# A change to a kernel

A Trainium2 kernel in raw Bass. Each change is traced through the code before it is run; then its result is given, and at the end why.

## The inputs

The reference program's inputs, by name, type and shape:

~~~text
L0_attn_hidden_states: float32 [8, 256, 256]
L0_attn_Wq: float32 [2048, 256]
L0_attn_Wk: float32 [2048, 256]
L0_attn_Wv: float32 [2048, 256]
L0_attn_Wg: float32 [2048, 256]
L0_attn_Wo: float32 [256, 2048]
L0_attn_Ws1: float32 [16, 256]
L0_attn_Ws2: float32 [1024, 16]
L0_attn_bs2: float32 [1024]
L0_attn_g_norm_weight: float32 [128]
L0_ffn_gate_W_packed: int32 [2048, 128]
L0_ffn_gate_scales: float32 [2048, 8]
L0_ffn_up_W_packed: int32 [2048, 128]
L0_ffn_up_scales: float32 [2048, 8]
L0_ffn_down_W_packed: int32 [256, 1024]
L0_ffn_down_scales: float32 [256, 64]
~~~

## The kernel

This version passes the check below. Parts that the changes do not touch are left out, as marked.

~~~python
from contextlib import ExitStack
import numpy as np
import concourse.bass as bass
from concourse import mybir
F32 = mybir.dt.float32
F32R = mybir.dt.float32r
F16 = mybir.dt.float16
I32 = mybir.dt.int32
ALU = mybir.AluOpType
ACT = mybir.ActivationFunctionType
AX_X = mybir.AxisListType.X
P = 128
B, T, D = 8, 256, 256
H, DK, DV, M = 16, 128, 128, 64
RANK = 16
MLP = 2048
HP = H // 2
BP = B // 2
TOK = 2 * T
KT = D // P
NT = TOK // P
NF = MLP // HP
EPS = 1e-5
CLAMP = 32.0
SCALE = DK ** -0.5
GELU_A, GELU_C = 0.044715, 0.7978845608028654
STEPS = HP * BP
GROUP = 32
SLOT_K = 3 * GROUP
W_VG, W_QK, W_GU, W_OD = range(4)
def build(nc, x, w_qkvg, w_packed, w_scaled, w_slot, w_slot1, g_norm, rope_tab, out):
    with ExitStack() as ctx:
        def sb(name, shape, dt=F32):
            return ctx.enter_context(nc.sbuf_tensor(name, shape, dt))
        def sem(name):
            return ctx.enter_context(nc.semaphore(name))
        acc = sb("acc", [P, BP * NT, D])
# ... lines 38 to 42 left out
        wod = [sb(f"wod_{s}", [P, 4, D], F32R) for s in ("hi", "lo")]
# ... lines 44 to 54 left out
        ident = sb("ident", [P, P])
# ... lines 56 to 63 left out
        G = [sb(f"G{i}", [P, NT * 256]) for i in range(2)]
        th = [sb(f"th{i}", [P, 256]) for i in range(2)]
        At = [sb(f"At{i}", [P, 3, P]) for i in range(4)]
        Wt = [sb(f"Wt{i}", [P, 3, P]) for i in range(4)]
# ... lines 68 to 70 left out
        og = sb("og", [P, NT * 256])
        ogT = [[sb(f"ogT_{s}{h}", [P, TOK], F32R) for h in range(2)] for s in ("hi", "lo")]
        inter = [[sb(f"inter_{s}{e}", [P, TOK], F32R) for e in range(2)] for s in ("hi", "lo")]
# ... lines 74 to 77 left out
        rs = sb("rs", [P, 8])
        rs2 = sb("rs2", [P, 8])
        ms = sb("ms", [P, 8])
        msn = sb("msn", [P, 8])
        mse = sb("mse", [P, 8])
        rstd = sb("rstd", [P, 8])
        scal = sb("scal", [P, 8])
        mhalf = sb("mhalf", [P, 8])
        bns = sb("bns", [P, NT, 6])
        mv = sb("mv", [P, NT, 2])
        bank = [ctx.enter_context(nc.psum_tensor(f"bank{i}", [P, 512], F32)) for i in range(8)]
        pj = bank[0:4]
        sc = bank[4:6]
        rg = bank[6:8]
        x_in = [sem(f"x_in{i}") for i in range(BP)]
        raw_in, packed_in, scaled_in, ws2_in = sem("raw_in"), sem("packed_in"), sem("scaled_in"), sem("ws2_in")
        ws1_in, const_in, out_sent = sem("ws1_in"), sem("const_in"), sem("out_sent")
        A_full, S_full, W_full, E_full = sem("A_full"), sem("S_full"), sem("W_full"), sem("E_full")
        ok_full, K_full, pT_full, o_full, ogT_full, out_full = (
            sem("ok_full"), sem("K_full"), sem("pT_full"), sem("o_full"), sem("ogT_full"), sem("out_full"))
# ... lines 98 to 101 left out
        A_off, W_off, v_ready, gtanh, p_ready, osq_done = (
            sem("A_off"), sem("W_off"), sem("v_ready"), sem("gtanh"), sem("p_ready"), sem("osq_done"))
# ... lines 104 to 106 left out
        A_diag, W_diag, G_ready, okz_done, mx_done = (
            sem("A_diag"), sem("W_diag"), sem("G_ready"), sem("okz_done"), sem("mx_done"))
        rs_done, rs2_done, ms_done, msn_done, mse_done, scal_done = (
            sem("rs_done"), sem("rs2_done"), sem("ms_done"), sem("msn_done"),
            sem("mse_done"), sem("scal_done"))
        og_done, ogT_lo, acc_done, qe_ready = sem("og_done"), sem("ogT_lo"), sem("acc_done"), sem("qe_ready")
        ff_arg, ff_gelu, inter_done = sem("ff_arg"), sem("ff_gelu"), sem("inter_done")
        cos_done, sin_done, clip_done, scan_done, enz_ready = (
            sem("cos_done"), sem("sin_done"), sem("clip_done"), sem("scan_done"), sem("enz_ready"))
        code_step = sem("code_step")
        ws2_lo, h1_lo = sem("ws2_lo"), sem("h1_lo")
        bn_done, mv_done, var_done, xn_done, xl_done = (
            sem("bn_done"), sem("mv_done"), sem("var_done"), sem("xn_done"), sem("xl_done"))
        mlp_w, down_w = sem("mlp_w"), sem("down_w")
        roped, inter_lo, pow_done, w_lo = (
            sem("roped"), sem("inter_lo"), sem("pow_done"), sem("w_lo"))
        const_set, consts, ws1_lo, xpow_done = sem("const_set"), sem("consts"), sem("ws1_lo"), sem("xpow_done")
        x_rows = x.rearrange("b (n p) d -> p (b n) d", p=P)
        out_rows = out.rearrange("b (n p) d -> p (b n) d", p=P)
        raw_k = raw[:, :].rearrange("p (k n) -> p k n", k=KT)
        mlp_raw = raw[:, 0:1024].rearrange("p (k n) -> p k n", k=KT)
        od_raw = raw[:, 1024:2048]
        xn = [og[:, :].rearrange("p (n d) -> p n d", n=NT), G[1][:, :].rearrange("p (n d) -> p n d", n=NT),
              vS[1][:, :, :], og[:, :].rearrange("p (n d) -> p n d", n=NT)]
        ws1 = osq[:, 0:KT * P].rearrange("p (k n) -> p k n", k=KT)
        ws1_s = [ogT[s][0][:, 0:KT * P].rearrange("p (k n) -> p k n", k=KT) for s in range(2)]
        xhl = (xh, xl)
        def wait(eng, s, value):
            if not isinstance(value, int) or value > 0:
                eng.wait_ge(s, value)
        def tokens(bp, tile=None):
            return slice(bp * TOK, (bp + 1) * TOK) if tile is None else slice(
                bp * TOK + tile * P, bp * TOK + (tile + 1) * P)
        def each_stage(eng, stage):
            for hp in range(HP):
                for bp in range(BP):
                    stage(hp, bp, hp == bp == 0, hp == HP - 1 and bp == BP - 1)
        def three(pe, dst, stat, mov, start, stop):
            pe.matmul(dst, stat[0], mov[0], start=start, stop=False)
            pe.matmul(dst, stat[0], mov[1], start=False, stop=False)
            return pe.matmul(dst, stat[1], mov[0], start=False, stop=stop)
        block = ctx.enter_context(nc.Block())
        @block.sync
        def _(sp):
            for bp in range(BP):
                sp.dma_start(acc[:, bp * NT:(bp + 1) * NT, :],
                             x_rows[:, bp * NT:(bp + 1) * NT, :]).then_inc(x_in[bp], 16)
                if bp == 0:
                    sp.dma_start(ws1, w_slot1).then_inc(ws1_in, 16)
                    sp.dma_start(raw[:, :], w_qkvg[0]).then_inc(raw_in, 16)
                    sp.dma_start(ws2_raw[:, :], w_slot[0]).then_inc(ws2_in, 16)
                    sp.dma_start(rope[:, :, :], rope_tab).then_inc(const_in, 16)
                    sp.dma_start(gn[:, :], g_norm).then_inc(const_in, 16)
                if bp == 1:
                    sp.dma_start(packed[:, :], w_packed[0]).then_inc(packed_in, 16)
                    sp.dma_start(scaled[:, :], w_scaled[0]).then_inc(scaled_in, 16)
            for hp in range(HP - 1):
                sp.wait_ge(w_lo, 4 * hp + 4)
                sp.wait_ge(ws2_lo, 4 * hp + 4)
                sp.dma_start(ws2_raw[:, :], w_slot[hp + 1]).then_inc(ws2_in, 16)
                sp.dma_start(raw[:, :], w_qkvg[hp + 1]).then_inc(raw_in, 16)
                sp.dma_start(packed[:, :], w_packed[hp + 1]).then_inc(packed_in, 16)
                sp.dma_start(scaled[:, :], w_scaled[hp + 1]).then_inc(scaled_in, 16)
            for bp in range(BP):
                sp.wait_ge(acc_done, 2 * ((HP - 1) * BP + bp + 1))
                sp.dma_start(out_rows[:, bp * NT:(bp + 1) * NT, :],
                             acc[:, bp * NT:(bp + 1) * NT, :]).then_inc(out_sent, 16)
            sp.wait_ge(out_sent, 16 * BP)
        @block.tensor
        def _(pe):
            def project_vg(n, bp, hp, i, free):
                if i == 0:
                    wait(pe, w_lo, 4 * hp + W_VG + 1)
                if free:
                    pe.wait_ge(ff_gelu if i % 2 == 0 else inter_done, 2 * (n - 1) + i // 2 + 1)
                for k in range(KT):
                    mm = three(pe, pj[i][:, :], [a[:, k, tokens(bp, i)] for a in xhl],
                               [w[:, k, :] for w in wvg], k == 0, k == KT - 1)
                mm.then_inc(vg_full, 1)
            def project_qk(n, bp, hp, i):
                if i == 0:
                    wait(pe, w_lo, 4 * hp + W_QK + 1)
                pe.wait_ge(G_ready, 4 * n + i + 1)
                for k in range(KT):
                    mm = three(pe, pj[i][:, :], [w[:, k, i * P:(i + 1) * P] for w in wqk],
                               [a[:, k, tokens(bp)] for a in xhl], k == 0, k == KT - 1)
                mm.then_inc(qk_full, 1)
            def mlp_up(st, bp, hp, i):
                if i == 0:
                    wait(pe, w_lo, 4 * hp + W_GU + 1)
                pe.wait_ge(cos_done, 4 * st + i + 1)
                col = (i % 2 * 2 + i // 2) * P
                for k in range(KT):
                    mm = three(pe, pj[i][:, :], [w[:, k, col:col + P] for w in wgu],
                               [a[:, k, tokens(bp)] for a in xhl], k == 0, k == KT - 1)
                mm.then_inc(ffn_full, 1)
            def slot_scores(n, bp, hp):
                if bp == 0:
                    pe.wait_ge(ws2_lo, 4 * hp + 4)
                pe.matmul(sc[0][:, :] if n is not None else sc[1][:, :],
                          ws2[:, :], h1[:, bp, :], start=True, stop=True).then_inc(S_full, 1)
            def slot_transpose(dst, src):
                for i in range(NT):
                    mm = pe.transpose(dst[:, i * P:(i + 1) * P], src[:, i * P:(i + 1) * P], ident[:, :])
                mm.then_inc(E_full, 1)
            def scores(st, bp, i, hp):
                h, b = i // 2, i % 2
# ... lines 214 to 219 left out
                pe.matmul(dst[:, T:T + P], qkT[:, 2 * h + 1, t0 + P:t0 + T], qkT[:, 2 * h, t0 + P:t0 + T],
                          start=True, stop=True).then_inc(A_full, 1)
            def slot_reads(st):
                pe.wait_ge(A_off, 4 * st + 4)
                pe.wait_ge(J_ready, st + 1)
                for b in range(2):
# ... lines 226 to 229 left out
                                  start=True, stop=False)
                    for dst, a, m in halves:
                        mm = pe.matmul(dst[:, c + P:c + T], esJ[:, 2 * b + 1, m], a[:, 2, :], start=False, stop=True)
                mm.then_inc(ok_full, 1)
            def slot_rows(st):
                pe.wait_ge(okz_done, st + 1)
                dst = sc[1]
                for i in range(NT):
                    mm = pe.transpose(dst[:, i * P:(i + 1) * P], okz[:, i * P:(i + 1) * P], ident[:, :])
                mm.then_inc(K_full, 1)
            def slot_weights(st, bp, b):
                t0 = b * T
                pair = [(sc[h], slice(h * M, (h + 1) * M)) for h in range(2)]
                for dst, g in pair:
                    pe.matmul(dst[:, 0:T], esT[bp % 2][g, t0:t0 + P], qe[g, t0:t0 + T], start=True, stop=True)
                for dst, g in pair:
                    mm = pe.matmul(dst[:, T:T + P], esT[bp % 2][g, t0 + P:t0 + T], qe[g, t0 + P:t0 + T],
                                   start=True, stop=True)
                mm.then_inc(W_full, 2)
            def values(st, bp, b):
                pe.wait_ge(W_off, 4 * st + 2 * b + 2)
                for h in range(2):
                    w = Wt[2 * b + h]
                    v0 = vS[bp % 2][:, 2 * b, h * DV:(h + 1) * DV]
                    v1 = vS[bp % 2][:, 2 * b + 1, h * DV:(h + 1) * DV]
                    c = h * DV
                    pe.matmul(rg[b][:, c:c + DV], w[:, 0, :], v0, start=True, stop=True)
                    c += 256
                    pe.matmul(rg[b][:, c:c + DV], w[:, 1, :], v0, start=True, stop=False)
                    mm = pe.matmul(rg[b][:, c:c + DV], w[:, 2, :], v1, start=False, stop=True)
                mm.then_inc(o_full, 1)
            def gated_transpose(done):
                pe.wait_ge(og_done, 2 * done)
                for h in range(2):
                    for i in range(NT):
                        mm = pe.transpose(rg[h][:, i * P:(i + 1) * P],
                                          og[:, i * 256 + h * DV:i * 256 + (h + 1) * DV], ident[:, :])
                    mm.then_inc(ogT_full, 1)
            def outputs(done, b, hp, free_okz):
                if b == 0:
                    pe.wait_ge(ogT_hi, 2 * done)
                    pe.wait_ge(ogT_lo, 2 * done)
                    pe.wait_ge(inter_lo, 2 * done)
                    wait(pe, w_lo, 4 * hp + W_OD + 1)
                elif free_okz is not None:
                    pe.wait_ge(okz_done, free_okz)
                for tt in range(2):
                    cols = slice((2 * b + tt) * P, (2 * b + tt + 1) * P)
                    for s in range(4):
                        src = ogT if s < 2 else inter
                        mm = three(pe, rg[1 - b][:, tt * D:(tt + 1) * D],
                                   [src[u][s % 2][:, cols] for u in range(2)],
                                   [w[:, s, :] for w in wod], s == 0, s == 3)
                mm.then_inc(out_full, 1)
            def transpose_x(bp):
                pe.wait_ge(xn_done, bp + 1)
                for k in range(KT):
                    if bp == 1:
                        pe.wait_ge(xh_done, k + 1)
                        pe.wait_ge(xl_done, k + 1)
                    if bp == 2 and k == 0:
                        pe.wait_ge(h1_done, 4)
                        pe.wait_ge(h1_lo, 2)
                    if bp == 2 and k == 1:
                        pe.wait_ge(h1_done, 4)
                        pe.wait_ge(h1_lo, 2)
                    if bp == 3 and k == 0:
                        pe.wait_ge(okz_done, 1)
                    if bp == 3 and k == 1:
                        pe.wait_ge(J_ready, 2)
                    for i in range(NT):
                        mm = pe.transpose(rg[k][:, i * P:(i + 1) * P], xn[bp][:, i, k::KT], ident[:, :])
                    mm.then_inc(xT_full, 1)
            def slot_inner(bp, dst):
                pe.wait_ge(xl_done, KT * (bp + 1))
                pe.wait_ge(xh_done, KT * (bp + 1))
                for k in range(KT):
                    mm = three(pe, dst[:, :], [w[:, k, :] for w in ws1_s],
                               [a[:, k, tokens(bp)] for a in xhl], k == 0, k == KT - 1)
                mm.then_inc(h1_full, 1)
            pe.wait_ge(consts, 1)
            transpose_x(0)
# ... lines 312 to 327 left out
            def stage(hp, bp, first, last):
# ... lines 329 to 375 left out
                else:
                    pe.wait_ge(acc_done, 2 * st - 1)
                for i in range(NT):
                    mm = pe.transpose(rg[1][:, i * P:(i + 1) * P], sm[:, i * P:(i + 1) * P], ident[:, :])
                mm.then_inc(pT_full, 1)
                if not last:
                    project_qk(st + 1, nbp, nhp, 0)
                    project_qk(st + 1, nbp, nhp, 1)
                pe.wait_ge(qe_ready, st + 1)
                if not last:
                    pe.wait_ge(es_ready, st + 2)
                    slot_transpose(rg[1], esT[nbp % 2])
                    pe.wait_ge(clip_done, st + 2)
                slot_weights(st, bp, 0)
                if not last:
                    project_qk(st + 1, nbp, nhp, 2)
                if first:
                    transpose_x(3)
                pe.wait_ge(W_off, 4 * st + 2)
                slot_weights(st, bp, 1)
                if not last:
                    project_qk(st + 1, nbp, nhp, 3)
                pe.wait_ge(v_ready, 4 * st + 4)
                if first:
                    slot_inner(3, rg[1])
                else:
                    pe.wait_ge(acc_done, 2 * st)
                values(st, bp, 0)
                if first:
                    pe.wait_ge(h1_done, 8)
                    pe.wait_ge(h1_lo, 4)
                elif not last:
                    pe.wait_ge(J_ready, st + 2)
                values(st, bp, 1)
            each_stage(pe, stage)
            gated_transpose(STEPS)
            outputs(STEPS, 0, HP - 1, None)
            outputs(STEPS, 1, HP - 1, None)
        @block.scalar
        def _(act):
            def split_hi(hp, which):
                if which == W_VG:
                    wait(act, vg_full, 16 * hp)
                    act.wait_ge(raw_in, 16 * hp + 16)
                    dst, src = wvg[0][:, :, :], raw_k[:, :, 512:1024]
                elif which == W_QK:
                    wait(act, qk_full, 16 * hp)
                    act.wait_ge(raw_in, 16 * hp + 16)
                    dst, src = wqk[0][:, :, :], raw_k[:, :, 0:512]
                elif which == W_GU:
                    wait(act, ffn_full, 16 * hp)
                    act.wait_ge(mlp_w, 2 * hp + 2)
                    dst, src = wgu[0][:, :, :], mlp_raw
                else:
                    wait(act, out_full, 8 * hp)
                    act.wait_ge(out_w, hp + 1)
                    act.wait_ge(down_w, 2 * hp + 2)
                    dst, src = wod[0][:, :, :].rearrange("p s c -> p (s c)"), od_raw
                act.activation(dst, src, ACT.Copy).then_inc(w_hi, 1)
            def prepare_scales(hp):
                act.wait_ge(scaled_in, 16 * hp + 16)
                act.activation(scaled[:, 0:512], scaled[:, 0:512], ACT.Copy, scale=2.0 ** 14)
                act.activation(scaled[:, 512:768], scaled[:, 512:768], ACT.Copy, scale=2.0 ** 13).then_inc(scales_set, 1)
            def prepare_out(hp):
                act.wait_ge(w_lo, 4 * hp + W_QK + 1)
                act.activation(od_raw[:, 0:512], scaled[:, 768:1280], ACT.Copy, scale=gn[:, 0:1]).then_inc(out_w, 1)
            def split_slot(hp):
                wait(act, S_full, BP * hp)
                act.wait_ge(ws2_in, 16 * hp + 16)
                act.activation(ws2[:, :], ws2_raw[:, :], ACT.Copy).then_inc(ws2_hi, 1)
            def copy_v(n, par, i):
                act.wait_ge(vg_full, 4 * n + i + 1)
                if i == 0:
                    wait(act, o_full, 2 * (n - 1))
                act.activation(vS[par][:, i, :], pj[i][:, 0:256], ACT.Copy).then_inc(v_ready, 1)
                wait(act, G_ready, 4 * n + i - 1)
                act.activation(th[i % 2][:, :], pj[i][:, 256:512], ACT.Tanh, scale=0.5).then_inc(gtanh, 1)
            def swap_halves(n, i):
                act.wait_ge(qk_full, 4 * n + i + 1)
                wait(act, roped, 4 * n + i - 1)
                act.activation(xs[i % 2][0:64, :], pj[i][64:128, :], ACT.Copy)
                act.activation(xs[i % 2][64:128, :], pj[i][0:64, :], ACT.Copy).then_inc(swapped, 1)
            def slot_exp(n, par):
                act.wait_ge(clip_done, n + 1)
                act.activation(esT[par][:, :], esT[par][:, :], ACT.Exp).then_inc(es_ready, 1)
            def copy_J(n, src):
                act.wait_ge(E_full, n + 1)
                wait(act, ok_full, n)
                act.activation(esJ[:, :, :].rearrange("p n m -> p (n m)"), src, ACT.Copy).then_inc(J_ready, 1)
            def softmax_exp(st):
                act.wait_ge(mx_done, st + 1)
                wait(act, pT_full, st)
                wait(act, rs_done, st)
                src = sc[1]
                for g in range(8):
                    c = slice(g * M, (g + 1) * M)
                    ins = act.activation(sm[:, c], src[:, c], ACT.Exp, bias=mx[:, g:g + 1], accum_out=ssum[:, g:g + 1])
                ins.then_inc(p_ready, 1)
            def off_diagonal(diag, done, dst, st, i, scale):
                act.wait_ge(diag, 4 * st + i + 1)
                act.activation(dst[i][:, 1, :], sc[i % 2][:, P:2 * P], ACT.Copy,
                               scale=scale).then_inc(done, 1)
            def square_o(st, b):
                act.wait_ge(o_full, 2 * st + b + 1)
                wait(act, ms_done, 2 * st + b)
                act.activation(osq[:, :], rg[b][:, :], ACT.Square).then_inc(osq_done, 1)
            def gated_hi(done, h):
                act.wait_ge(ogT_full, 2 * (done - 1) + h + 1)
                wait(act, out_full, 2 * (done - 1))
                act.activation(ogT[0][h][:, :], rg[h][:, :], ACT.Copy).then_inc(ogT_hi, 1)
            def gate_square(st, e):
                act.wait_ge(ffn_full, 4 * st + 2 * e + 1)
                wait(act, inter_done, 2 * (st - 1) + e + 1)
                act.activation(ffa[e][:, :], pj[2 * e][:, :], ACT.Square,
                               scale=GELU_A ** 0.5).then_inc(ff_sq, 1)
            def gate_tanh(st, e):
                act.wait_ge(ff_arg, 2 * st + e + 1)
                act.activation(ffb[e][:, :], ffb[e][:, :], ACT.Tanh, scale=GELU_C).then_inc(ff_tanh, 1)
            def hidden_hi(st, e):
                act.wait_ge(inter_done, 2 * st + e + 1)
                wait(act, out_full, 2 * st)
                act.activation(inter[0][e][:, :], ffb[e][:, :], ACT.Copy).then_inc(inter_hi, 1)
            def x_hi(bp):
                for k in range(KT):
                    act.wait_ge(xT_full, KT * bp + k + 1)
                    act.activation(xh[:, k, tokens(bp)], rg[k][:, :], ACT.Copy).then_inc(xh_done, 1)
            def inner_copy(bp, src):
                act.wait_ge(h1_full, bp + 1)
                for g in range(2):
                    rows = slice(g * GROUP, g * GROUP + RANK)
                    act.activation(h1[rows, bp, :], src[rows, :], ACT.Copy).then_inc(h1_done, 1)
            act.wait_ge(ws1_in, 16)
            for k in range(KT):
                ins = act.activation(ws1_s[0][:, k, :], ws1[:, k, :], ACT.Copy)
            ins.then_inc(ws1_hi, 1)
            act.wait_ge(const_set, 4)
            split_hi(0, W_VG)
# ... lines 513 to 522 left out
            act.wait_ge(const_in, 32)
            act.activation(gn[:, :], gn[:, :], ACT.Copy, scale=0.5).then_inc(gn_half, 1)
            act.wait_ge(gn_half, 1)
            prepare_out(0)
            x_hi(1)
            swap_halves(0, 0)
            swap_halves(0, 1)
            copy_J(0, sc[0][:, :])
            split_hi(0, W_GU)
            swap_halves(0, 2)
            inner_copy(1, rg[0])
            swap_halves(0, 3)
            def stage(hp, bp, first, last):
                st = 4 * hp + bp
                npar = (bp + 1) % 2
                a_args = (A_diag, A_off, At, st)
                w_args = (W_diag, W_off, Wt, st)
                more = hp < HP - 1
                off_diagonal(*a_args, 0, SCALE)
                off_diagonal(*a_args, 1, SCALE)
                gate_square(st, 0)
                gate_tanh(st, 0)
                if bp == 1:
                    split_hi(hp, W_OD)
                if bp == 3 and more:
                    split_hi(hp + 1, W_VG)
                off_diagonal(*a_args, 2, SCALE)
                off_diagonal(*a_args, 3, SCALE)
                gate_square(st, 1)
# ... lines 552 to 556 left out
                    slot_exp(st + 1, npar)
                if first:
                    x_hi(2)
                if not last:
                    copy_v(st + 1, npar, 0)
                    copy_v(st + 1, npar, 1)
                if first:
                    inner_copy(2, rg[1])
                if bp == 3 and more:
                    split_hi(hp + 1, W_QK)
                    prepare_scales(hp + 1)
                    prepare_out(hp + 1)
                softmax_exp(st)
                if not last:
                    copy_v(st + 1, npar, 2)
                    copy_v(st + 1, npar, 3)
                hidden_hi(st, 0)
                hidden_hi(st, 1)
                if not last:
                    swap_halves(st + 1, 0)
                    swap_halves(st + 1, 1)
                    copy_J(st + 1, rg[1][:, :])
                off_diagonal(*w_args, 0, 1.0)
                off_diagonal(*w_args, 1, 1.0)
                if bp == 3 and more:
                    split_hi(hp + 1, W_GU)
                if bp == 2 and more:
                    split_slot(hp + 1)
                if not last:
                    swap_halves(st + 1, 2)
                if first:
                    x_hi(3)
                off_diagonal(*w_args, 2, 1.0)
                off_diagonal(*w_args, 3, 1.0)
                if not last:
                    swap_halves(st + 1, 3)
                if first:
                    inner_copy(3, rg[1])
                square_o(st, 0)
                square_o(st, 1)
            each_stage(act, stage)
            gated_hi(STEPS, 0)
            gated_hi(STEPS, 1)
        @block.vector
        def _(dve):
            cos = rope[:, 0, :].unsqueeze(1).to_broadcast([P, 2, T])
            sin = rope[:, 1, :].unsqueeze(1).to_broadcast([P, 2, T])
            def two(ap):
                return ap.rearrange("p (b t) -> p b t", b=2)
            def diagonal(full, done, dst, st, i, mask, used):
                dve.wait_ge(full, 4 * st + i + 1)
                wait(dve, *used)
                src = sc[i % 2][:, 0:3 * P].rearrange("p (n t) -> p n t", n=3)
                dve.tensor_tensor(dst[i][:, 0:3:2, :], src[:, 0:3:2, :], mask[:, :, :], ALU.mult).then_inc(done, 1)
            def sum_squares(st, b):
                dve.wait_ge(osq_done, 2 * st + b + 1)
                wait(dve, msn_done, st)
                dve.tensor_reduce(ms[:, 4 * b:4 * b + 4], osq[:, :].rearrange("p (g d) -> p g d", g=4),
                                  AX_X, ALU.add).then_inc(ms_done, 1)
            def norm_arg(done):
                dve.wait_ge(ms_done, 2 * done)
                dve.wait_ge(rs2_done, done)
                wait(dve, mse_done, done - 1)
                dve.tensor_tensor(msn[:, :], ms[:, :], rs2[:, :], ALU.mult).then_inc(msn_done, 1)
                dve.wait_ge(msn_done, done)
                wait(dve, pow_done, done - 1)
                dve.tensor_scalar(mse[:, :], msn[:, :], 1.0 / DV, EPS, ALU.mult, ALU.add).then_inc(mse_done, 1)
            def gate_scale(done):
                dve.wait_ge(pow_done, done)
                wait(dve, og_done, 2 * (done - 1))
                dve.tensor_tensor(scal[:, :], rstd[:, :], rs[:, :], ALU.mult).then_inc(scal_done, 1)
                dve.wait_ge(scal_done, done)
                wait(dve, ogT_full, 2 * (done - 1))
            def gate_o(par, b):
                for q in range(4):
                    c = slice((4 * b + q) * P, (4 * b + q + 1) * P)
                    ins = dve.scalar_tensor_tensor(
                        out=og[:, c], in0=rg[b][:, q * P:(q + 1) * P], scalar=scal[:, 4 * b + q:4 * b + q + 1],
                        in1=G[par][:, c], op0=ALU.mult, op1=ALU.mult)
                ins.then_inc(og_done, 1)
            def gated_lo(done, h):
                dve.wait_ge(ogT_hi, 2 * (done - 1) + h + 1)
                wait(dve, out_full, 2 * (done - 1))
                dve.tensor_tensor(ogT[1][h][:, :], rg[h][:, :], ogT[0][h][:, :].bitcast(F32),
                                  ALU.subtract).then_inc(ogT_lo, 1)
            def clip(n, par, src):
                dve.wait_ge(S_full, n + 1)
                wait(dve, W_full, 4 * (n - 1))
                wait(dve, scan_done, 2 * (n - 1))
                dve.tensor_scalar(esT[par][:, :], src, CLAMP, -CLAMP, ALU.min, ALU.max).then_inc(clip_done, 1)
# ... lines 647 to 659 left out
            def invert(n, par, b):
                dve.wait_ge(scan_done, 2 * n + b + 1)
                c = slice(b * T, (b + 1) * T)
                dve.reciprocal(enzT[par][:, c], enzT[par][:, c]).then_inc(enz_ready, 1)
            def softmax_in(st, par):
                dve.wait_ge(ok_full, st + 1)
                dve.wait_ge(enz_ready, 2 * st + 2)
                wait(dve, K_full, st)
                dve.tensor_tensor(okz[:, :], rg[0][:, :], enzT[par][:, :], ALU.mult).then_inc(okz_done, 1)
            def softmax_max(st):
                dve.wait_ge(K_full, st + 1)
                wait(dve, p_ready, st)
                dve.tensor_reduce(mx[:, :], sc[1][:, :].rearrange("p (g m) -> p g m", m=M),
                                  AX_X, ALU.max, negate=True).then_inc(mx_done, 1)
# ... lines 674 to 680 left out
            def add_share(done, bp, b):
                dve.wait_ge(out_full, 2 * (done - 1) + b + 1)
                wait(dve, acc_done, 2 * (done - 1) + b)
                a = acc[:, bp * NT + 2 * b:bp * NT + 2 * b + 2, :].rearrange("p n c -> p (n c)")
                dve.tensor_tensor(a, rg[1 - b][:, :], a, ALU.add).then_inc(acc_done, 1)
            def gate_arg(st, e):
                dve.wait_ge(ff_sq, 2 * st + e + 1)
                wait(dve, inter_lo, 2 * (st - 1) + e + 1)
                dve.scalar_tensor_tensor(out=ffb[e][:, :], in0=ffa[e][:, :], scalar=1.0, in1=pj[2 * e][:, :],
                                         op0=ALU.add, op1=ALU.mult).then_inc(ff_arg, 1)
            def gate_gelu(st, e):
                dve.wait_ge(ff_tanh, 2 * st + e + 1)
                dve.scalar_tensor_tensor(out=ffa[e][:, :], in0=ffb[e][:, :], scalar=1.0, in1=pj[2 * e][:, :],
                                         op0=ALU.add, op1=ALU.mult).then_inc(ff_gelu, 1)
            def hidden(st, e):
                dve.wait_ge(ff_gelu, 2 * st + e + 1)
                dve.wait_ge(ffn_full, 4 * st + 2 * e + 2)
                dve.tensor_tensor(ffb[e][:, :], pj[2 * e + 1][:, :], ffa[e][:, :], ALU.mult).then_inc(inter_done, 1)
            def slot_query(st, par):
                dve.wait_ge(pT_full, st + 1)
                wait(dve, W_full, 4 * st)
                dve.tensor_tensor(qe[:, :], rg[1][:, :], enzT[par][:, :], ALU.mult).then_inc(qe_ready, 1)
            def rope_cos(n, i):
                dve.wait_ge(swapped, 4 * n + i + 1)
                wait(dve, roped, 4 * n + i - 1)
                dve.tensor_tensor(two(ra[i % 2][:, :]), two(pj[i][:, :]), cos, ALU.mult).then_inc(cos_done, 1)
            def rope_sin(n, i):
                dve.tensor_tensor(two(xs[i % 2][:, :]), two(xs[i % 2][:, :]), sin, ALU.mult).then_inc(sin_done, 1)
            def decode(hp, part):
                if part == 0:
                    dve.wait_ge(packed_in, 16 * hp + 16)
                    ins = dve.tensor_scalar(packed[:, :], packed[:, :], 0xFF, None, ALU.bitwise_and)
                else:
                    dve.wait_ge(code_step, 5 * hp + part)
                if part == 1:
                    ins = dve.scalar_tensor_tensor(out=codes[:, :], in0=packed[:, :], scalar=12, in1=packed[:, :],
                                                   op0=ALU.logical_shift_left, op1=ALU.bitwise_or)
                if part == 2:
                    ins = dve.tensor_scalar(packed[:, :], codes[:, :], 9, 0x0E000E00, ALU.logical_shift_left,
                                            ALU.bitwise_and)
                if part == 3:
                    ins = dve.tensor_scalar(codes[:, :], codes[:, :], 12, -0x7FFF8000, ALU.logical_shift_left,
                                            ALU.bitwise_and)
                if part == 4:
                    ins = dve.tensor_tensor(packed[:, :], packed[:, :], codes[:, :], ALU.bitwise_or)
                ins.then_inc(code_step, 1)
# ... lines 727 to 744 left out
            def x_lo(bp):
                for k in range(KT):
                    dve.wait_ge(xh_done, KT * bp + k + 1)
                    dve.tensor_tensor(xl[:, k, tokens(bp)], rg[k][:, :], xh[:, k, tokens(bp)].bitcast(F32),
                                      ALU.subtract).then_inc(xl_done, 1)
            def slot_lo(hp):
                rows = slice(GROUP, 2 * GROUP)
                dve.wait_ge(ws2_hi, hp + 1)
                dve.tensor_tensor(ws2[rows, :], ws2_raw[rows, :], ws2[rows, :].bitcast(F32),
                                   ALU.subtract).then_inc(ws2_lo, 4)
            def inner_lo(bp, src):
                dve.wait_ge(h1_done, 2 * bp + 2)
                dve.tensor_tensor(h1[2 * GROUP:2 * GROUP + RANK, bp, :], src[0:RANK, :],
                                  h1[0:RANK, bp, :].bitcast(F32), ALU.subtract).then_inc(h1_lo, 1)
            normalise(0)
            x_lo(0)
# ... lines 761 to 773 left out
            x_lo(1)
            cumulate(0, 0)
            dve.wait_ge(const_in, 32)
            for i in range(4):
                rope_cos(0, i)
                rope_sin(0, i)
                if i == 2:
                    inner_lo(1, rg[0])
            def stage(hp, bp, first, last):
                st = 4 * hp + bp
                par, npar, pbp = bp % 2, (bp + 1) % 2, (bp - 1) % BP
                more = hp < HP - 1
                a_args = (A_full, A_diag, At, st)
                w_args = (W_full, W_diag, Wt, st)
                if bp == 3 and more:
                    slot_lo(hp + 1)
                diagonal(*a_args, 0, mask_a, (ok_full, st))
                if not first:
                    sum_squares(st - 1, 1)
                diagonal(*a_args, 1, mask_a, (ok_full, st))
                if first:
                    invert(0, 0, 0)
                else:
                    norm_arg(st)
                gate_arg(st, 0)
                if first:
# ... lines 800 to 863 left out
                if not last:
                    rope_cos(st + 1, 2)
                    rope_sin(st + 1, 2)
                    rope_cos(st + 1, 3)
                    rope_sin(st + 1, 3)
                if first:
                    inner_lo(3, rg[1])
                sum_squares(st, 0)
                if bp == 1 and more:
                    decode(hp + 1, 1)
                if bp == 2 and more:
                    decode(hp + 1, 3)
            each_stage(dve, stage)
            sum_squares(STEPS - 1, 1)
            norm_arg(STEPS)
            gate_scale(STEPS)
            gate_o((BP - 1) % 2, 0)
            gate_o((BP - 1) % 2, 1)
            gated_lo(STEPS, 0)
            gated_lo(STEPS, 1)
            add_share(STEPS, BP - 1, 0)
            add_share(STEPS, BP - 1, 1)
        @block.gpsimd
        def _(pool):
            def split_lo(hp, which):
                pool.wait_ge(w_hi, 4 * hp + which + 1)
                if which == W_VG:
                    dst, src, hi = wvg[1][:, :, :], raw_k[:, :, 512:1024], wvg[0][:, :, :]
                elif which == W_QK:
                    dst, src, hi = wqk[1][:, :, :], raw_k[:, :, 0:512], wqk[0][:, :, :]
                elif which == W_GU:
                    dst, src, hi = wgu[1][:, :, :], mlp_raw, wgu[0][:, :, :]
                else:
                    dst, src, hi = (wod[1][:, :, :].rearrange("p s c -> p (s c)"), od_raw,
                                    wod[0][:, :, :].rearrange("p s c -> p (s c)"))
                pool.tensor_tensor(dst, src, hi.bitcast(F32), ALU.subtract).then_inc(w_lo, 1)
            def dequantise(hp, which):
                halves = packed[:, :].bitcast(F16).rearrange("p (n two) -> p n two", two=2)
                pool.wait_ge(code_step, 5 * hp + 5)
                pool.wait_ge(scales_set, hp + 1)
                if which == W_GU:
                    pool.wait_ge(w_lo, 4 * hp + W_QK + 1)
                    for k in range(KT):
                        pool.tensor_tensor(mlp_raw[:, k, :], halves[:, 0:512, k], scaled[:, 0:512],
                                           ALU.mult).then_inc(mlp_w, 1)
                else:
                    for e in range(2):
                        pool.tensor_tensor(od_raw[:, 512 + e * D:512 + (e + 1) * D], halves[:, 512:768, e],
                                           scaled[:, 512:768], ALU.mult).then_inc(down_w, 1)
            def rotate(n, i):
                pool.wait_ge(cos_done, 4 * n + i + 1)
                pool.wait_ge(sin_done, 4 * n + i + 1)
                wait(pool, A_full, 4 * n)
                pool.tensor_tensor(qkT[:, i, :], ra[i % 2][:, :], xs[i % 2][:, :], ALU.add).then_inc(roped, 1)
            def norm_pow(done):
                pool.wait_ge(mse_done, done)
                wait(pool, scal_done, done - 1)
                pool.tensor_tensor(rstd[:, :], mse[:, :], mhalf[:, :], ALU.pow).then_inc(pow_done, 1)
            def hidden_lo(st, e):
                pool.wait_ge(inter_hi, 2 * st + e + 1)
                pool.tensor_tensor(inter[1][e][:, :], ffb[e][:, :], inter[0][e][:, :].bitcast(F32),
                                   ALU.subtract).then_inc(inter_lo, 1)
# ... lines 926 to 939 left out
            def x_pow(bp):
                pool.wait_ge(var_done, bp + 1)
                if bp:
                    pool.wait_ge(xn_done, bp)
                pool.tensor_tensor(rstd[:, 0:NT], mse[:, 0:NT], mhalf[:, 0:NT], ALU.pow).then_inc(xpow_done, 1)
# ... lines 945 to 955 left out
            rotate(0, 3)
            def stage(hp, bp, first, last):
                st = 4 * hp + bp
                more = hp < HP - 1
                if first:
                    x_pow(2)
                else:
                    norm_pow(st)
                if bp == 1:
                    dequantise(hp, W_OD)
                    split_lo(hp, W_OD)
                if bp == 3 and more:
                    split_lo(hp + 1, W_VG)
                    split_lo(hp + 1, W_QK)
                if first:
                    x_pow(3)
                if bp == 3 and more:
                    dequantise(hp + 1, W_GU)
                hidden_lo(st, 0)
                hidden_lo(st, 1)
                if not last:
                    for i in range(4):
                        rotate(st + 1, i)
                        if i == 1 and bp == 3 and more:
                            split_lo(hp + 1, W_GU)
            each_stage(pool, stage)
            norm_pow(STEPS)
def lay_out(a):
    c = np.ascontiguousarray
    def heads(w):
        return w.reshape(HP, 2, P, P, KT).transpose(0, 3, 4, 1, 2)
    q, k, v, g = (heads(a[f"L0_attn_{n}"]) for n in ("Wq", "Wk", "Wv", "Wg"))
    qk = np.stack([q, k], axis=4).reshape(HP, P, KT, 512)
    vg = np.stack([v, g], axis=3).reshape(HP, P, KT, 512)
    qkvg = np.concatenate([qk, vg], axis=3).reshape(HP, P, KT * 1024)
    def units(w):
        return w.reshape(HP, P, 2, w.shape[1]).transpose(0, 3, 2, 1).reshape(HP, w.shape[1], 2 * P)
    down = a["L0_ffn_down_W_packed"].reshape(D, HP, P).transpose(1, 2, 0)
    packed = np.concatenate([units(a["L0_ffn_gate_W_packed"]), units(a["L0_ffn_up_W_packed"]), down], axis=2)
    rep = P // (D // 32)
    gs, us = (np.repeat(units(a[f"L0_ffn_{n}_scales"]), rep, axis=1) for n in ("gate", "up"))
    ds = np.repeat(a["L0_ffn_down_scales"].reshape(D, HP, 8).transpose(1, 2, 0), rep, axis=1)
    wo = a["L0_attn_Wo"].reshape(D, HP, 2, P).transpose(1, 3, 2, 0).reshape(HP, P, 2 * D)
    scaled = np.concatenate([gs, us, ds, wo], axis=2)
    slot = np.zeros((HP, SLOT_K, P), a["L0_attn_Ws2"].dtype)
    slot1 = np.zeros((P, KT, P), a["L0_attn_Ws1"].dtype)
    for g in range(0, SLOT_K, GROUP):
        slot[:, g:g + RANK] = a["L0_attn_Ws2"].reshape(HP, P, RANK).transpose(0, 2, 1)
        slot[:, g + RANK] = a["L0_attn_bs2"].reshape(HP, P)
        slot1[:, :, g:g + RANK] = a["L0_attn_Ws1"].reshape(RANK, P, KT).transpose(1, 2, 0)
    return {"x": c(a["L0_attn_hidden_states"]), "w_qkvg": c(qkvg), "w_packed": c(packed), "w_scaled": c(scaled),
            "w_slot": c(slot), "w_slot1": slot1, "g_norm": c(a["L0_attn_g_norm_weight"].reshape(P, 1))}
def rope_table():
    pos = np.arange(T, dtype=np.float32)
    inv = (1.0 / np.power(np.float32(10000.0), np.arange(0, DK, 2, dtype=np.float32) / np.float32(DK))).astype(np.float32)
    ang = inv[:, None] * pos[None, :]
    cos, sin = np.cos(ang).astype(np.float32), np.sin(ang).astype(np.float32)
    return np.ascontiguousarray(np.stack([np.concatenate([cos, cos]), np.concatenate([-sin, sin])], axis=1))
def kernel(**inputs):
# ... lines 1015 to 1019 left out
    args = [nc.dram_tensor(f"in_{n}", a.shape, mybir.dt.from_np(a.dtype), kind="ExternalInput").ap()
            for n, a in arrays.items()]
    out = nc.dram_tensor("out_0", (B, T, D), F32, kind="ExternalOutput").ap()
# ... lines 1023 to 1026 left out
~~~

## The check

Each version is built for the chip and then run in the instruction-level simulator with its race detector on. The run must end, and the outputs must be finite and agree with the reference within bounds. A version can fail by a data race, a semaphore race, a deadlock, NaN or inf, wrong values, a read of memory that it has not written, or a refusal by the build. The simulator fills memory that was never written with NaN and refuses most reads of bytes that still belong to an earlier tile. The race detector takes semaphore waits and drains, with what follows from them, as order. Queue order serves between TensorE's matmuls and transposes, except in the row-tile case below; on another engine it does not order a compute instruction's write after an earlier compute instruction's read, whatever the distance. It also counts as data races, when nothing orders them, two engines on one PSUM bank and 32-partition quadrant, reads included; two matmuls from different row tiles of one tiling mode into one bank and quadrant; and two Pool instructions in which different Q7 cores both read or both write the same 16 partitions, the cores being counted from each operand's start partition. A wait on an engine's compute instruction covers its earlier compute instructions. Most reads of SBUF or PSUM bytes last written under another tensor's name are refused, padding included.

## Change 1, to the kernel above

~~~diff
--- before.py
+++ after.py
@@ -122,6 +122,7 @@
             sem("roped"), sem("inter_lo"), sem("pow_done"), sem("w_lo"))
         const_set, consts, ws1_lo, xpow_done = sem("const_set"), sem("consts"), sem("ws1_lo"), sem("xpow_done")
         x_rows = x.rearrange("b (n p) d -> p (b n) d", p=P)
+        last_hi, last_lo = sem("last_hi"), sem("last_lo")
         out_rows = out.rearrange("b (n p) d -> p (b n) d", p=P)
         raw_k = raw[:, :].rearrange("p (k n) -> p k n", k=KT)
         mlp_raw = raw[:, 0:1024].rearrange("p (k n) -> p k n", k=KT)
@@ -137,6 +138,10 @@
         def tokens(bp, tile=None):
             return slice(bp * TOK, (bp + 1) * TOK) if tile is None else slice(
                 bp * TOK + tile * P, bp * TOK + (tile + 1) * P)
+        def weight_bank(st, i):
+            return pj[i] if st == STEPS - 1 and i > 1 else sc[i % 2]
+        def score_bank(st, i):
+            return sc[i % 2]
         def each_stage(eng, stage):
             for hp in range(HP):
                 for bp in range(BP):
@@ -167,11 +172,15 @@
                 sp.dma_start(raw[:, :], w_qkvg[hp + 1]).then_inc(raw_in, 16)
                 sp.dma_start(packed[:, :], w_packed[hp + 1]).then_inc(packed_in, 16)
                 sp.dma_start(scaled[:, :], w_scaled[hp + 1]).then_inc(scaled_in, 16)
-            for bp in range(BP):
+            for bp in range(BP - 1):
                 sp.wait_ge(acc_done, 2 * ((HP - 1) * BP + bp + 1))
                 sp.dma_start(out_rows[:, bp * NT:(bp + 1) * NT, :],
                              acc[:, bp * NT:(bp + 1) * NT, :]).then_inc(out_sent, 16)
-            sp.wait_ge(out_sent, 16 * BP)
+            for b in range(2):
+                rows = slice((BP - 1) * NT + 2 * b, (BP - 1) * NT + 2 * b + 2)
+                sp.wait_ge(acc_done, 2 * STEPS - 1 + b)
+                sp.dma_start(out_rows[:, rows, :], acc[:, rows, :]).then_inc(out_sent, 16)
+            sp.wait_ge(out_sent, 16 * (BP + 1))
         @block.tensor
         def _(pe):
             def project_vg(n, bp, hp, i, free):
@@ -239,7 +248,7 @@
                 mm.then_inc(K_full, 1)
             def slot_weights(st, bp, b):
                 t0 = b * T
-                pair = [(sc[h], slice(h * M, (h + 1) * M)) for h in range(2)]
+                pair = [(weight_bank(st, 2 * b + h), slice(h * M, (h + 1) * M)) for h in range(2)]
                 for dst, g in pair:
                     pe.matmul(dst[:, 0:T], esT[bp % 2][g, t0:t0 + P], qe[g, t0:t0 + T], start=True, stop=True)
                 for dst, g in pair:
@@ -281,6 +290,26 @@
                                    [src[u][s % 2][:, cols] for u in range(2)],
                                    [w[:, s, :] for w in wod], s == 0, s == 3)
                 mm.then_inc(out_full, 1)
+            def last_transpose(b):
+                pe.wait_ge(og_done, 2 * STEPS - 1 + b)
+                for h in range(2):
+                    for i in (2 * b, 2 * b + 1):
+                        c = h * 256 + i % 2 * P
+                        mm = pe.transpose(sc[b][:, c:c + P], og[:, i * 256 + h * DV:i * 256 + (h + 1) * DV],
+                                          ident[:, :])
+                    mm.then_inc(ogT_full, 1)
+            def last_outputs(b, units):
+                for tt in range(2):
+                    cols = slice((2 * b + tt) * P, (2 * b + tt + 1) * P)
+                    for s in units:
+                        src = ogT if s < 2 else inter
+                        if tt == 0 and s < 2:
+                            pe.wait_ge(last_hi, 2 * b + s + 1)
+                            pe.wait_ge(last_lo, 2 * b + s + 1)
+                        mm = three(pe, pj[2 * b + tt][:, 0:D], [src[u][s % 2][:, cols] for u in range(2)],
+                                   [w[:, s, :] for w in wod], s == 2, s == 1)
+                    if s == 1:
+                        mm.then_inc(out_full, 1)
             def transpose_x(bp):
                 pe.wait_ge(xn_done, bp + 1)
                 for k in range(KT):
@@ -391,8 +420,14 @@
                     project_qk(st + 1, nbp, nhp, 2)
                 if first:
                     transpose_x(3)
-                pe.wait_ge(W_off, 4 * st + 2)
+                if last:
+                    pe.wait_ge(inter_done, 2 * STEPS)
+                else:
+                    pe.wait_ge(W_off, 4 * st + 2)
                 slot_weights(st, bp, 1)
+                if last:
+                    pe.wait_ge(inter_lo, 2 * STEPS)
+                    last_outputs(0, (2, 3))
                 if not last:
                     project_qk(st + 1, nbp, nhp, 3)
                 pe.wait_ge(v_ready, 4 * st + 4)
@@ -408,9 +443,10 @@
                     pe.wait_ge(J_ready, st + 2)
                 values(st, bp, 1)
             each_stage(pe, stage)
-            gated_transpose(STEPS)
-            outputs(STEPS, 0, HP - 1, None)
-            outputs(STEPS, 1, HP - 1, None)
+            last_outputs(1, (2, 3))
+            for b in range(2):
+                last_transpose(b)
+                last_outputs(b, (0, 1))
         @block.scalar
         def _(act):
             def split_hi(hp, which):
@@ -471,9 +507,9 @@
                     c = slice(g * M, (g + 1) * M)
                     ins = act.activation(sm[:, c], src[:, c], ACT.Exp, bias=mx[:, g:g + 1], accum_out=ssum[:, g:g + 1])
                 ins.then_inc(p_ready, 1)
-            def off_diagonal(diag, done, dst, st, i, scale):
+            def off_diagonal(diag, done, dst, st, bank_of, i, scale):
                 act.wait_ge(diag, 4 * st + i + 1)
-                act.activation(dst[i][:, 1, :], sc[i % 2][:, P:2 * P], ACT.Copy,
+                act.activation(dst[i][:, 1, :], bank_of(st, i)[:, P:2 * P], ACT.Copy,
                                scale=scale).then_inc(done, 1)
             def square_o(st, b):
                 act.wait_ge(o_full, 2 * st + b + 1)
@@ -535,8 +571,8 @@
             def stage(hp, bp, first, last):
                 st = 4 * hp + bp
                 npar = (bp + 1) % 2
-                a_args = (A_diag, A_off, At, st)
-                w_args = (W_diag, W_off, Wt, st)
+                a_args = (A_diag, A_off, At, st, score_bank)
+                w_args = (W_diag, W_off, Wt, st, weight_bank)
                 more = hp < HP - 1
                 off_diagonal(*a_args, 0, SCALE)
                 off_diagonal(*a_args, 1, SCALE)
@@ -566,12 +602,15 @@
                     split_hi(hp + 1, W_QK)
                     prepare_scales(hp + 1)
                     prepare_out(hp + 1)
+                if last:
+                    hidden_hi(st, 0)
+                    hidden_hi(st, 1)
                 softmax_exp(st)
                 if not last:
                     copy_v(st + 1, npar, 2)
                     copy_v(st + 1, npar, 3)
-                hidden_hi(st, 0)
-                hidden_hi(st, 1)
+                    hidden_hi(st, 0)
+                    hidden_hi(st, 1)
                 if not last:
                     swap_halves(st + 1, 0)
                     swap_halves(st + 1, 1)
@@ -595,18 +634,21 @@
                 square_o(st, 0)
                 square_o(st, 1)
             each_stage(act, stage)
-            gated_hi(STEPS, 0)
-            gated_hi(STEPS, 1)
+            for b in range(2):
+                for h in range(2):
+                    act.wait_ge(ogT_full, 2 * (STEPS - 1) + 2 * b + h + 1)
+                    act.activation(ogT[0][h][:, b * 256:(b + 1) * 256], sc[b][:, h * 256:(h + 1) * 256],
+                                   ACT.Copy).then_inc(last_hi, 1)
         @block.vector
         def _(dve):
             cos = rope[:, 0, :].unsqueeze(1).to_broadcast([P, 2, T])
             sin = rope[:, 1, :].unsqueeze(1).to_broadcast([P, 2, T])
             def two(ap):
                 return ap.rearrange("p (b t) -> p b t", b=2)
-            def diagonal(full, done, dst, st, i, mask, used):
+            def diagonal(full, done, dst, st, bank_of, i, mask, used):
                 dve.wait_ge(full, 4 * st + i + 1)
                 wait(dve, *used)
-                src = sc[i % 2][:, 0:3 * P].rearrange("p (n t) -> p n t", n=3)
+                src = bank_of(st, i)[:, 0:3 * P].rearrange("p (n t) -> p n t", n=3)
                 dve.tensor_tensor(dst[i][:, 0:3:2, :], src[:, 0:3:2, :], mask[:, :, :], ALU.mult).then_inc(done, 1)
             def sum_squares(st, b):
                 dve.wait_ge(osq_done, 2 * st + b + 1)
@@ -783,8 +825,8 @@
                 st = 4 * hp + bp
                 par, npar, pbp = bp % 2, (bp + 1) % 2, (bp - 1) % BP
                 more = hp < HP - 1
-                a_args = (A_full, A_diag, At, st)
-                w_args = (W_full, W_diag, Wt, st)
+                a_args = (A_full, A_diag, At, st, score_bank)
+                w_args = (W_full, W_diag, Wt, st, weight_bank)
                 if bp == 3 and more:
                     slot_lo(hp + 1)
                 diagonal(*a_args, 0, mask_a, (ok_full, st))
@@ -873,16 +915,43 @@
                     decode(hp + 1, 1)
                 if bp == 2 and more:
                     decode(hp + 1, 3)
+            def last_gate(b):
+                c = slice(4 * b, 4 * b + 4)
+                dve.wait_ge(ms_done, 2 * STEPS - 1 + b)
+                if b == 0:
+                    dve.wait_ge(rs2_done, STEPS)
+                    dve.wait_ge(pow_done, STEPS - 1)
+                dve.tensor_tensor(msn[:, c], ms[:, c], rs2[:, c], ALU.mult).then_inc(msn_done, 1)
+                dve.wait_ge(msn_done, STEPS + b)
+                dve.tensor_scalar(mse[:, c], msn[:, c], 1.0 / DV, EPS, ALU.mult, ALU.add).then_inc(mse_done, 1)
+                if b == 0:
+                    sum_squares(STEPS - 1, 1)
+                dve.wait_ge(pow_done, STEPS + b)
+                if b == 0:
+                    dve.wait_ge(og_done, 2 * (STEPS - 1))
+                    dve.wait_ge(ogT_full, 2 * (STEPS - 1))
+                dve.tensor_tensor(scal[:, c], rstd[:, c], rs[:, c], ALU.mult).then_inc(scal_done, 1)
+                dve.wait_ge(scal_done, STEPS + b)
+                gate_o((BP - 1) % 2, b)
+            def last_gated_lo(b):
+                for h in range(2):
+                    dve.wait_ge(last_hi, 2 * b + h + 1)
+                    dve.tensor_tensor(ogT[1][h][:, b * 256:(b + 1) * 256], sc[b][:, h * 256:(h + 1) * 256],
+                                      ogT[0][h][:, b * 256:(b + 1) * 256].bitcast(F32), ALU.subtract).then_inc(last_lo, 1)
+            def last_share(b):
+                for tt in range(2):
+                    i = 2 * b + tt
+                    dve.wait_ge(out_full, 2 * (STEPS - 1) + i + 1)
+                    a = acc[:, (BP - 1) * NT + i, :]
+                    ins = dve.tensor_tensor(a, pj[i][:, 0:D], a, ALU.add)
+                ins.then_inc(acc_done, 1)
             each_stage(dve, stage)
-            sum_squares(STEPS - 1, 1)
-            norm_arg(STEPS)
-            gate_scale(STEPS)
-            gate_o((BP - 1) % 2, 0)
-            gate_o((BP - 1) % 2, 1)
-            gated_lo(STEPS, 0)
-            gated_lo(STEPS, 1)
-            add_share(STEPS, BP - 1, 0)
-            add_share(STEPS, BP - 1, 1)
+            last_gate(0)
+            last_gate(1)
+            last_gated_lo(0)
+            last_gated_lo(1)
+            last_share(0)
+            last_share(1)
         @block.gpsimd
         def _(pool):
             def split_lo(hp, which):
@@ -979,7 +1048,12 @@
                         if i == 1 and bp == 3 and more:
                             split_lo(hp + 1, W_GU)
             each_stage(pool, stage)
-            norm_pow(STEPS)
+            for b in range(2):
+                c = slice(4 * b, 4 * b + 4)
+                pool.wait_ge(mse_done, STEPS + b)
+                if b == 0:
+                    pool.wait_ge(scal_done, STEPS - 1)
+                pool.tensor_tensor(rstd[:, c], mse[:, c], mhalf[:, c], ALU.pow).then_inc(pow_done, 1)
 def lay_out(a):
     c = np.ascontiguousarray
     def heads(w):
~~~

### Trace

1. Hunks, in the diff's order.
- New semaphores `last_hi`, `last_lo`.
- `weight_bank(st, i)`: `pj[i]` for st 31 and i 2 or 3, else `sc[i % 2]`. `score_bank` is always `sc[i % 2]`.
- SP: the last `acc` quarter goes out in two DMAs, on `acc_done` 63 and 64; the final wait is `out_sent` 80.
- PE `slot_weights`: destination from `weight_bank`.
- PE: new `last_transpose(b)` (sc[b], `ogT_full`) and `last_outputs(b, units)` (`pj[2b+tt]`, `out_full`).
- PE last stage: `inter_done` 64 replaces `W_off` 126 before `slot_weights(…, 1)`; then `inter_lo` 64 and `last_outputs(0, (2, 3))`.
- PE tail: rebuilt from the new helpers.
- ACT: `off_diagonal` takes a bank function; `hidden_hi` goes before `softmax_exp` in the last stage; the tail reads `sc[b]`.
- DVE: `diagonal` takes a bank function; the tail becomes `last_gate`, `last_gated_lo`, `last_share`.
- Pool: the last `norm_pow` is split into two column halves.

2. SP. `acc_done` ends at 64, since `last_share(b)` increments once per b: 62 + 1 = 63, then 64. The slices are rows 12:14 and 14:16, where `(BP-1)*NT` is 12. Three DMAs plus two give 5 × 16 = 80. The `acc_done` increment sits on the tt = 1 add, and a wait on an instruction covers the engine's earlier ones, so the tt = 0 rows are covered too.

3. Weight scores in pj[2], pj[3]. Are these banks free at st 31? They held `mlp_up` results. Their DVE readers are `gate_arg`, `gate_gelu` and `hidden`, the last counted by `inter_done` 64. ACT's `gate_square` reads pj[2] and raises `ff_sq`, which `gate_arg` waits for. `pe.wait_ge(inter_done, 2 * STEPS)` therefore covers every reader. Dropping `W_off` 126 there is harmless, because sc[0] and sc[1] are not rewritten by this call. The two row groups (partitions 0:64 and 64:128 of `esT`) go to separate banks. Closed.

4. Does `inter_done` 64 bring a new cycle on PE? Before, ACT ran both `hidden_hi` ahead of the W `off_diagonal` calls, so `W_off` 126 already implied `inter_done` 64. No new dependency arises there.

5. `hidden_hi` before `softmax_exp` on ACT. It needs `inter_done` 64 and `out_full` 62. Could DVE place `hidden(31, 1)` after a wait on `p_ready`? The DVE calls there and the PE placement of `outputs` lie in the left-out part of `stage`. Partial evidence: `copy_v(st+1, …, 1)` before `softmax_exp` needs `vg_full`, hence `inter_done` 2·st+1, so `hidden(st, 0)` must come early in ordinary stages. For e = 1 the position is not printed; this stays open.

6. `last_outputs(0, (2, 3))`: pj[0] and pj[1], columns 0:256. Start is at s = 2 and stop at s = 1, and each (b, tt) has its own bank, so no start clears another open group, as the Trainium skill's PSUM page requires for a 2 KiB bank. `inter_done` 64 frees pj[0] and pj[1]; `inter_lo` 64 covers both split halves of `inter`. The `wod` weights for hp 7 were already waited for by an `outputs` call in hp 7 if that call is where the stage order suggests; the call itself is not printed.
`last_outputs(1, (2, 3))` overwrites pj[2], pj[3] after `values(st, bp, 1)`, whose `W_off` wait is 4·31 + 4 = 128. ACT's `off_diagonal` itself waited for `W_diag`, so both readers are done. Closed.

7. `last_gate` counts. At b = 0: `ms_done` 63 from `sum_squares(31, 0)`, `msn_done` 32, `mse_done` 32. Pool waits for 32 and raises `pow_done` to 32; `scal_done` becomes 32. `sum_squares(31, 1)` needs `osq_done` 64 and writes `ms` columns 4:8, disjoint from 0:4. At b = 1 the values are `ms_done` 64 and 33 for each of the others. Overwriting `mse` is ordered by `pow_done` 31, `rstd` by `scal_done` 31, and `og` by `ogT_full` 62. `gate_o(1, b)` raises `og_done` to 63 and 64. No stall in the counts.

8. `last_transpose(b)`. Is sc[b] free first? PE has waited for `W_off` 126 and 128, so the old readers are done. Now its increments:
`for h in range(2):` … `mm = pe.transpose(sc[b][:, c:c + P], …)` … `mm.then_inc(ogT_full, 1)`.
For b = 0, h = 0 writes columns 0:256 of sc[0] and raises `ogT_full` to 63. Then h = 1 writes columns 256:512 of the same bank sc[0] and raises it to 64.
The ACT tail waits `act.wait_ge(ogT_full, 2 * (STEPS - 1) + 2 * b + h + 1)`. For b = 0, h = 0 that is 63, after which it reads `sc[b][:, h * 256:(h + 1) * 256]`, i.e. sc[0] columns 0:256. Does anything hold PE's h = 1 transposes until that read ends? PE has no wait between the h = 0 and h = 1 groups; its next waits are `last_hi` and `last_lo` in `last_outputs`, after both groups. ACT does not wait for 64 before its first read.
A TensorE write and a ScalarE read thus meet in one bank on all four quadrants, unordered. The PSUM page of the Trainium skill says disjoint columns do not help: collisions go by bank × quadrant. The old `gated_transpose` gave each h its own bank `rg[h]`; the new layout makes the bank go by b and keeps the per-h increment.

9. The same bank from the reading side. DVE's `last_gated_lo(0)` starts with `last_hi` 1 and reads sc[0] columns 0:256. ACT's second read, sc[0] columns 256:512, waits only for `ogT_full` 64. Nothing orders these two reads, and the check counts reads of one bank by two engines. DVE's read can also meet PE's h = 1 writes if those are late. For b = 1 the pattern repeats in sc[1] (65, 66).

10. Remaining tail. `last_share` waits for `out_full` 63 to 66, one per pj bank; `last_outputs` increments once per (b, tt) only when s == 1, giving four. Each pj bank has one writer and then one reader. `ogT` may be overwritten: `out_full` 62 was waited for in ACT's `hidden_hi(31, …)`. DVE order `last_gate(1)`, then `last_gated_lo(0)`, makes no cycle, because `last_gate(1)` waits for nothing that PE does after its `last_lo` waits. All new operands are SBUF or PSUM on engines that reach them, and Pool touches SBUF only. Closed.

11. Weighing. The only open stall is the unprinted position of `hidden(31, 1)` in step 5, and nothing printed shows a cycle. The bank conflicts in steps 8 and 9 hold by the missing waits on every schedule: PE's h = 1 transposes against ACT's h = 0 read of sc[0], then ACT's second read against DVE's first. The forecast is that the version fails with a data race on PSUM bank sc[0] in the tail.

Verdict before the run: it fails with a data race (chance of passing: 4 in 100).

### Result

The version failed with a data race.

~~~text
PsumBankConflict: PSUM bank conflict (core 0): Activation READ(bank4) and the earlier PE WRITE(bank4) both use PSUM bank 4, partitions 0-31, and nothing orders them: the earlier instruction is PE instruction #5692 and engine Activation is only synchronized with PE instructions through #5690.
Prior Instruction I-7239 :  PE Matmult out=[dt.float32@bank4_set+384:[[512, 128], [1, 128]]] in=[dt.float32@ident_set:[[128, 128], [1, 128]], dt.float32@og_set+384:[[1024, 128], [1, 128]]] start_tensor_calc=True stop_tensor_calc=True is_transpose=True tile_size=(128, 128) tile_position=(0, 0)  update:S[ogT_full]++1
Current Instruction I-10432 : ACT Activation wait:S[ogT_full]>=63 out=[dt.float32r@ogT_hi0_set:[[512, 128], [1, 256]]] in=[dt.float32@bank4_set:[[512, 128], [1, 256]], 0, 1, 0] func=ActivationFunctionType.Copy  update:S[last_hi]++1
~~~

## Why change 1 failed

Another version passed the same check. Against the failing version:

~~~diff
--- before.py
+++ after.py
@@ -142,6 +142,8 @@
             return pj[i] if st == STEPS - 1 and i > 1 else sc[i % 2]
         def score_bank(st, i):
             return sc[i % 2]
+        def last_bank(b, h):
+            return (sc if b == 0 else rg)[h]
         def each_stage(eng, stage):
             for hp in range(HP):
                 for bp in range(BP):
@@ -294,9 +296,8 @@
                 pe.wait_ge(og_done, 2 * STEPS - 1 + b)
                 for h in range(2):
                     for i in (2 * b, 2 * b + 1):
-                        c = h * 256 + i % 2 * P
-                        mm = pe.transpose(sc[b][:, c:c + P], og[:, i * 256 + h * DV:i * 256 + (h + 1) * DV],
-                                          ident[:, :])
+                        mm = pe.transpose(last_bank(b, h)[:, i % 2 * P:(i % 2 + 1) * P],
+                                          og[:, i * 256 + h * DV:i * 256 + (h + 1) * DV], ident[:, :])
                     mm.then_inc(ogT_full, 1)
             def last_outputs(b, units):
                 for tt in range(2):
@@ -637,7 +638,7 @@
             for b in range(2):
                 for h in range(2):
                     act.wait_ge(ogT_full, 2 * (STEPS - 1) + 2 * b + h + 1)
-                    act.activation(ogT[0][h][:, b * 256:(b + 1) * 256], sc[b][:, h * 256:(h + 1) * 256],
+                    act.activation(ogT[0][h][:, b * 256:(b + 1) * 256], last_bank(b, h)[:, 0:256],
                                    ACT.Copy).then_inc(last_hi, 1)
         @block.vector
         def _(dve):
@@ -936,7 +937,7 @@
             def last_gated_lo(b):
                 for h in range(2):
                     dve.wait_ge(last_hi, 2 * b + h + 1)
-                    dve.tensor_tensor(ogT[1][h][:, b * 256:(b + 1) * 256], sc[b][:, h * 256:(h + 1) * 256],
+                    dve.tensor_tensor(ogT[1][h][:, b * 256:(b + 1) * 256], last_bank(b, h)[:, 0:256],
                                       ogT[0][h][:, b * 256:(b + 1) * 256].bitcast(F32), ALU.subtract).then_inc(last_lo, 1)
             def last_share(b):
                 for tt in range(2):
~~~

`last_transpose` gives both value halves of one b the same bank: `pe.transpose(sc[b][:, c:c + P], …)` with `c = h * 256 + i % 2 * P`, yet raises `ogT_full` after each h. ACT waits only for `2 * (STEPS - 1) + 2 * b + h + 1`, which is 63 for b = 0, h = 0, then reads columns 0:256 of `sc[0]`, bank 4. PE goes on to h = 1 with no wait. The named write at `bank4_set+384` is its second transpose (h = 1, i = 1), #5692, while 63 orders ACT only through #5690, the last h = 0 transpose. The columns are disjoint, but the check's rule, like the Trainium skill's PSUM page, goes by bank and quadrant.

The passing kernel kept the same increment per h safely because `gated_transpose` wrote `rg[h]`, one bank per h.

`last_bank(b, h)` restores that: `sc[h]` for b = 0 and `rg[h]` for b = 1, used by the PE writes, the ACT reads and the DVE reads. This is a cure, since each wait again covers the tail's only transposes into its bank. A chip would be exposed too: the PSUM page measures a TensorE write against a ScalarE read on one bank and quadrant as a collision, with wrong data (this kernel on a chip: not run).

The trace in hindsight. Step 8 decided it: PE's h = 1 transposes into `sc[0]` against ACT's read released at `ogT_full` 63, the pair the message names. Step 9's first conflict, DVE's first read against ACT's second in one bank, follows from the printed waits but is not in the message; the passing version lacks it, as the two halves sit in different banks. Steps 5 and 6 rested on left-out lines (the place of `hidden(31, 1)` and of the `W_OD` wait). The passing version keeps those lines and the moved `hidden_hi`, so its pass settles both for the simulator.

To carry over. When transposes are repacked so that two groups share one PSUM bank, check whether a semaphore raised after the first group lets another engine read that bank while TensorE still writes the second; disjoint columns give no protection.
